# A change to a kernel

A Trainium2 kernel in raw Bass. Each change is traced through the code before it is run; then its result is given, and at the end why.

## The inputs

From the reference program:

~~~python
kernel_name = 'mk_conv_preact_d4_conv_nchw64_r2_196aa5'
~~~

The reference program's inputs, by name, type and shape:

~~~text
x: float32 [4, 32, 64, 64]
L0_conv_W: float32 [1, 1, 9216, 16]
L0_conv_pw: float32 [16, 32, 1, 1]
L0_conv_pb: float32 [16]
L0_conv_cw: float32 [16, 16, 3, 3]
L0_conv_cb: float32 [16]
L1_conv_weights: float32 [32, 32, 9]
L1_conv_tap_offsets: float32 [9, 2]
L2_conv_gk1: float32 [4, 16, 32, 4, 4]
L2_conv_gk2: float32 [4, 1, 16, 1, 1]
L2_conv_w1: float32 [4, 32, 32, 3, 3]
L2_conv_b1: float32 [4, 32]
L2_conv_gamma1: float32 [4, 32]
L2_conv_beta1: float32 [4, 32]
L2_conv_w2: float32 [4, 32, 32, 3, 3]
L2_conv_b2: float32 [4, 32]
L2_conv_gamma2: float32 [4, 32]
L2_conv_beta2: float32 [4, 32]
L3_conv_w1: float32 [10, 32, 32, 3, 3]
L3_conv_w2: float32 [10, 32, 32, 3, 3]
L3_conv_alpha: float32 [10]
L3_conv_bn1_gamma: float32 [32]
L3_conv_bn1_beta: float32 [32]
L3_conv_bn1_mean: float32 [32]
L3_conv_bn1_var: float32 [32]
L3_conv_bn2_gamma: float32 [32]
L3_conv_bn2_beta: float32 [32]
L3_conv_bn2_mean: float32 [32]
L3_conv_bn2_var: float32 [32]
~~~

## The kernel

This version passes the check below. Parts that the changes do not touch are left out, as marked.

~~~python
from contextlib import ExitStack
import concourse.bass as bass
from concourse import mybir
F32 = mybir.dt.float32
F32R = mybir.dt.float32r
I32 = mybir.dt.int32
ALU = mybir.AluOpType
ACT = mybir.ActivationFunctionType
AX = mybir.AxisListType
B, C, H, W = 4, 32, 64, 64
P = B * C
PIX = H * W
E0 = 16
NE = 4
NM = 10
TAPS = 9
PW = W + 2
PH = 68
CH = 512
NCH = PIX // CH
CR = CH // W
EPS = 1e-5
SPAN = 2 * PW + 2
S0 = CH + SPAN - 2
TAIL = H * PW - NCH * CH
CROWS = 8
PROWS = 14
REP = H - CROWS + 1
QI = CROWS + 2
NIMG = PH * PW
NPIX = B * PIX
WIN = 3
FAR = H + 1
FROWS = 2 * FAR + H + 1
FCOLS = 2 * FAR + PW + 1
# ... lines 36 to 39 left out
HALVES = ((6, 27), (27, H - 1 - PROWS))
def span(g):
    return max(g - 1, 0), max(1 - g, 0), W - abs(g - 1)
PB, CB, B1, G1, BE1, B2, G2, BE2 = 0, 1, 2, 3, 4, 5, 9, 13
N1G, N1B, N1M, N1V, N2G, N2B, N2M, N2V, AL, DY, DX = 17, 18, 19, 20, 21, 22, 23, 24, 25, 35, 44
NPAR = 53
def build(nc, x, w0, pw, cw, w1, w2a, w2b, w3a, w3b, par, out):
    ctx = ExitStack()
    with ctx:
        cursor = [nc.sbuf_base]
        def sb(name, shape, dt=F32, at=None):
            size = 4
            for n in shape[1:]:
                size *= n
            size = -(-size // 32) * 32
            if at is None:
                at = -(-cursor[0] // 32) * 32
                cursor[0] = at + size
            return nc.alloc_sbuf_tensor_at(name, shape, dt, offset=at), at, at + size
        def sem(name):
            return ctx.enter_context(nc.semaphore(name))
        X = sb("X", [P, PIX])[0]
        U, u_at, _ = sb("U", [P, PIX])
        IMG = sb("IMG", [P, PH * PW])[0]
        PAR = sb("PAR", [P, NPAR])[0]
        ST = sb("ST", [P, NCH, 6])[0]
        MV = sb("MV", [P, 2])[0]
        VE = sb("VE", [P, 1])[0]
        RS = sb("RS", [P, 1])[0]
        NMR = sb("NMR", [P, 1])[0]
        MHALF = sb("MHALF", [P, 4])[0]
        WE = sb("WE", [P, 4, C])[0]
        W1R = sb("W1R", [P, C, TAPS])[0]
        CO = sb("CO", [P, 4, TAPS])[0]
        CX = sb("CX", [P, TAPS])[0]
        XG = sb("XG", [P, 1])[0]
        CT = sb("CT", [P, TAPS])[0]
        OFF = sb("OFF", [P, 4, 2 * TAPS])[0]
        OFI = sb("OFI", [P, 2 * TAPS], I32)[0]
        FARN = sb("FARN", [P, 1], I32)[0]
        FC = sb("FC", [P, 4, TAPS])[0]
        INS = sb("INS", [P, 2])[0]
        WT = sb("WT", [P, C, TAPS])[0]
# ... lines 83 to 86 left out
        AVG = sb("AVG", [P, B, C])[0]
        ID = sb("ID", [P, P])[0]
        S3 = sb("S3", [P, 8])[0]
        top = cursor[0]
        HI, a, b_ = sb("HI", [P, PH * PW], F32R)
        LO = sb("LO", [P, PH * PW], F32R)[0]
        P1 = sb("P1", [P, PH * PW])[0]
        HS = [sb(f"HS{i}", [P, B, S0], F32R)[0] for i in range(2)]
        LS = [sb(f"LS{i}", [P, B, S0], F32R)[0] for i in range(2)]
        TS = [sb("TS0", [96, B, CH], F32R)[0], sb("TS1", [96, B, CH], F32R, at=u_at)[0]]
        WA = sb("WA", [P, 3, CH], F32R)[0]
        WB = sb("WB", [P, 3, CH], F32R)[0]
        WC = sb("WC", [96, CH], F32R)[0]
        PT, pt_at, _ = sb("PT", [P, 4 * CH + 64])
        RA = sb("RA", [P, 3, CH], at=pt_at)[0]
        PWB = sb("PWB", [P, 2, B, E0])[0]
        CWB = sb("CWB", [P, 6, B, E0])[0]
        PARA = sb("PARA", [P, 5, CH])[0]
        PROD = [sb(f"PROD{i}", [P, CH])[0] for i in range(2)]
        RED = [sb(f"RED{i}", [P, P])[0] for i in range(2)]
# ... lines 107 to 111 left out
        SKF, _, skf_end = sb("SK", [P, B * NIMG])
        SK = SKF[:, :].rearrange("p (b n) -> p b n", b=B)
        SH = SKF[:, 0:NE * B * QI * W].rearrange("p (e b n) -> p e b n", e=NE, b=B)
        H1 = sb("H1", [P, B, CROWS * W])[0]
        CS = sb("CS", [P, B, 7 * W])[0]
        Z = sb("Z", [P, NE, CH])[0]
        T2 = [sb(f"T2{i}", [P, CH])[0] for i in range(4)]
        RR = [sb(f"RR{i}", [P, PROWS * (W - 2)])[0] for i in range(2)]
# ... lines 120 to 124 left out
        NA = sb("NA", [P, NE, 3])[0]
        AS = sb("AS", [P, 3])[0]
        OT = [sb(f"OT{i}", [P, CH])[0] for i in range(4)]
        assert cursor[0] <= hi_end
        cursor[0] = skf_end
        FE = sb("FE", [P, FROWS * PW])[0]
        FS = sb("FS", [P, CR + 1, FCOLS])[0]
        FW = sb("FW", [P, CR + 1, W + 1])[0]
        FB = sb("FB", [P, 4, P])[0]
        assert cursor[0] <= hi_end, (cursor[0], hi_end)
        ps = [ctx.enter_context(nc.psum_tensor(f"ps{i}", [P, CH], F32)) for i in range(8)]
        x_in = [sem(f"x_in{i}") for i in range(4)]
        w_pw, w_cw, w_main, w_par, w_l1, w_l2, w_l3 = (sem(f"w_{n}") for n in ("pw", "cw", "main", "par", "l1", "l2", "l3"))
        zeroed = sem("zeroed")
# ... lines 139 to 154 left out
        pt_sb = sem("pt_sb")
        strip_hi = [sem(f"strip_hi{i}") for i in range(2)]
        strip0 = [sem(f"strip0_{i}") for i in range(2)]
        t_done = sem("t_done")
        mult_done = sem("mult_done")
        red_done = sem("red_done")
        tr_done = sem("tr_done")
# ... lines 162 to 204 left out
        sh_avg = sem("sh_avg")
        d_done = sem("d_done")
        far_known = sem("far_known")
        far_image = sem("far_image")
# ... lines 209 to 213 left out
        far_over = sem("far_over")
        def rows(ap, r, n, c=1, w=W):
            return ap[:, r * PW:(r + n) * PW].rearrange("p (r c) -> p r c", c=PW)[:, :, c:c + w]
        def hidden_copy(e, g):
            pixel0, col0, width = span(g)
            src = H1[32 * e:32 * e + 32, :, :].rearrange("p b (r c) -> p b r c", c=W)[:, :, :, pixel0:pixel0 + width]
            dst = SH[32 * g:32 * g + 32, e, :, W:(1 + CROWS) * W].rearrange("p b (r c) -> p b r c", c=W)[:, :, :, col0:col0 + width]
            return dst, src
        block = ctx.enter_context(nc.Block())
        @block.sync
        def _(sp):
# ... lines 225 to 236 left out
            def stack_hi(s, half, n):
                m = n + 2 * PW
                for b in range(B):
                    for g in range(3):
                        sp.dma_start(HS[half][32 * g:32 * g + 32, b, 0:m].bitcast(F32),
                                     HI[32 * b:32 * b + 32, bass.ds(s * CH + g, m)].bitcast(F32)).then_inc(strip_hi[half], 16)
            def stack_lo(s, half, n):
                m = n + 2 * PW
                for b in range(B):
                    for g, stack in enumerate((HS, LS)):
                        sp.dma_start(stack[half][96:128, b, 0:m].bitcast(F32),
                                     LO[32 * b:32 * b + 32, bass.ds(s * CH + g, m)].bitcast(F32)).then_inc(strip0[half], 16)
            def stack_third(s, half, n):
                for b in range(B):
                    for dy in range(3):
                        sp.dma_start(TS[half][32 * dy:32 * dy + 32, b, 0:n].bitcast(F32),
                                     LO[32 * b:32 * b + 32, bass.ds(s * CH + dy * PW + 2, n)].bitcast(F32)).then_inc(strip0[half], 16)
            def repeat_hi(half, n, count):
                m = n + 2 * PW
                sp.wait_ge(strip_hi[half], 16 * 12 * count)
                sp.dma_start(LS[half][0:96, :, 0:m].bitcast(F32), HS[half][0:96, :, 0:m].bitcast(F32)).then_inc(strip0[half], 16)
            for half in range(2):
                sp.wait_ge(hi_done, half + 2)
                stack_hi(half, half, CH)
                sp.wait_ge(lo_done, half + 2)
                stack_lo(half, half, CH)
                if half:
                    sp.wait_ge(lo_done, NCH)
                    sp.wait_ge(pw_done, NCH)
                stack_third(half, half, CH)
                repeat_hi(half, CH, 1)
            with sp.Fori(1, 4) as it:
                for half in range(2):
                    sp.wait_ge(t_done, 32 * it - 16 + 16 * half)
                    stack_hi(2 * it + half, half, CH)
                    stack_lo(2 * it + half, half, CH)
                    stack_third(2 * it + half, half, CH)
                    repeat_hi(half, CH, it + 1)
            sp.wait_ge(t_done, 16 * 7)
            stack_hi(NCH, 0, TAIL)
            stack_lo(NCH, 0, TAIL)
            stack_third(NCH, 0, TAIL)
            repeat_hi(0, TAIL, 5)
            def copy_rows(img, groups, r0, r1, ready):
                n = (r1 - r0 - 1) * PW + W
                for b in range(B):
                    for g in range(groups):
                        a = r0 * PW
                        sp.dma_start(SK[32 * g:32 * g + 32, b, a:a + n], img[32 * b:32 * b + 32, a + g:a + g + n]).then_inc(ready, 16)
            sp.wait_ge(img_v, 2)
            sp.wait_ge(img_a, 2)
            copy_rows(IMG, 4, 19, 43, part1[0])
            sp.wait_ge(img_v, 3)
            sp.wait_ge(img_a, 3)
            copy_rows(IMG, 4, 43, 67, part1[1])
            sp.wait_ge(img_v, 5)
            sp.wait_ge(img_a, 5)
            copy_rows(IMG, 3, 18, 42, part3[0])
            sp.wait_ge(img_v, 6)
            sp.wait_ge(img_a, 6)
            copy_rows(IMG, 3, 42, 66, part3[1])
            for i, (r0, r1, k) in enumerate(((0, 18, 3), (18, 42, 6), (42, 66, 8))):
                sp.wait_ge(g_done, k)
# ... lines 300 to 306 left out
        def _(gp):
            n = [0]
            def step(ins):
                n[0] += 1
                ins.then_inc(pstep, 1)
                gp.wait_ge(pstep, n[0])
            gp.memset(PWB[:, :, :, :], 0.0).then_inc(zeroed, 1)
            gp.memset(CWB[:, :, :, :], 0.0).then_inc(zeroed, 1)
            gp.memset(P1[:, :], 0.0).then_inc(zeroed, 1)
            for m in (HI, LO, IMG):
                gp.memset(m[:, 0:PW + 1].bitcast(F32), 0.0).then_inc(zeroed, 1)
                gp.memset(m[:, PW + W + 1:(H + 1) * PW + W + 1].bitcast(F32).rearrange("p (r c) -> p r c", c=PW)[:, :, 0:PW - W], 0.0).then_inc(zeroed, 1)
                gp.memset(m[:, (H + 1) * PW + 1:PH * PW].bitcast(F32), 0.0).then_inc(zeroed, 1)
            gp.memset(MHALF[:, :], -0.5).then_inc(zeroed, 1)
            step(gp.memset(ID[:, :], 0.0))
            step(gp.affine_select(out=ID[:, :], in_=ID[:, :], compare_op=ALU.not_equal, fill=1.0, base=0,
                                  pattern=[[-1, P]], channel_multiplier=1))
            for w in (W2A[96:128, :, :], W2B[96:128, :, :, :], W3A[96:128, :], W3B[96:128, :]):
                gp.memset(w, 0.0).then_inc(zeroed, 1)
            gp.wait_ge(zeroed, 17)
            def rstd(k):
                gp.wait_ge(var_ready, k)
                gp.tensor_tensor(RS[:, :], VE[:, :], MHALF[:, 0:1], ALU.pow).then_inc(rstd_ready, 1)
                gp.wait_ge(rstd_ready, k)
            rstd(1)
            for k in range(NCH):
                gp.wait_ge(hi_done, k + 1)
                gp.tensor_tensor(rows(LO, 1 + k * CR, CR), U[:, k * CH:(k + 1) * CH].rearrange("p (r c) -> p r c", c=W),
                                 rows(HI, 1 + k * CR, CR).bitcast(F32), ALU.subtract).then_inc(lo_done, 1)
            step(gp.memset(AVG[:, :, :], 0.0))
            for b in range(B):
# ... lines 338 to 343 left out
            lim, flo, fra, ins_ = (OFF[:, i, :] for i in range(4))
            step(gp.tensor_scalar(lim, off, float(-FAR), float(FAR), ALU.max, ALU.min))
            step(gp.tensor_copy(OFI[:, :], lim))
            step(gp.tensor_copy(flo, OFI[:, :]))
# ... lines 348 to 407 left out
            def clear_pads(last):
                gp.memset(SK[:, :, 0:PW], 0.0).then_inc(sk_pads, 1)
                sk = SK[:, :, PW:19 * PW].rearrange("p b (r c) -> p b r c", c=PW)
                gp.memset(sk[:, :, :, 0:1], 0.0).then_inc(sk_pads, 1)
                gp.memset(sk[:, :, :, W - last:W], 0.0).then_inc(sk_pads, 1)
            gp.wait_ge(t_done, 132)
            clear_pads(2)
            rstd(2)
            gp.wait_ge(far_known, 1)
            far = gp.value_load(FARN[0:1, 0:1], min_val=0, max_val=1)
            with gp.If(far > 0):
                gp.wait_ge(far_over, 1)
            for m in (CS[:, :, :], IMG2[:, :]):
                gp.memset(m, 0.0).then_inc(zeroed, 1)
            gp.wait_ge(c1_done, NCH)
            for e in range(NE):
                gp.memset(SH[:, e, :, 0:W], 0.0).then_inc(zeroed, 1)
            rstd(3)
            sh = SH[:, :, :, :].rearrange("p e b (r c) -> p (e b) r c", c=W)
            gp.memset(SH[96:128, :, :, :], 0.0).then_inc(zeroed, 1)
            gp.wait_ge(zeroed, 24)
            gp.memset(sh[0:96, :, QI - 1, :], 0.0).then_inc(zeroed, 1)
            gp.wait_ge(zeroed, 25)
            gp.memset(sh[0:96, :, :, 0], 0.0).then_inc(zeroed, 1)
            gp.wait_ge(zeroed, 26)
            gp.memset(sh[0:96, :, :, W - 1], 0.0).then_inc(zeroed, 1)
            gp.wait_ge(zeroed, 27)
            gp.wait_ge(bm_ready, 1)
            gp.tensor_tensor(Q2[:, 7, 1:2], Q2[:, 7, 0:1], MHALF[:, 0:1], ALU.pow).then_inc(bm_done, 1)
# ... lines 437 to 458 left out
        def _(act):
            act.wait_ge(zeroed, 2)
            for b in range(B):
                act.dma_start(PWB[32 * b:32 * b + 32, :, b, :], pw).then_inc(w_pw, 16)
            for b in range(B):
                act.dma_start(CWB[16 * b:16 * b + 16, 0:3, b, :], cw[:, 0, :, :]).then_inc(w_cw, 16)
                act.dma_start(CWB[64 + 16 * b:80 + 16 * b, 0:3, b, :], cw[:, 1, :, :]).then_inc(w_cw, 16)
                act.dma_start(CWB[16 * b:16 * b + 16, 3:6, b, :], cw[:, 2, :, :]).then_inc(w_cw, 16)
            act.wait_ge(zeroed, 13)
            for k in range(NCH):
                act.wait_ge(u0_done, k + 1)
                act.activation(rows(HI, 1 + k * CR, CR), U[:, k * CH:(k + 1) * CH].rearrange("p (r c) -> p r c", c=W), ACT.Copy).then_inc(hi_done, 1)
            for k in range(NCH):
                act.wait_ge(pw_done, k + 1)
# ... lines 473 to 475 left out
                for d in range(2):
                    p = slice(64 * d, 64 * d + 64)
                    act.activation(rows(P1[p, :], 1 - d + k * CR, CR), src[p, :].rearrange("p (r c) -> p r c", c=W), ACT.Relu,
                                   bias=PAR[p, PB:PB + 1]).then_inc(p1_done, 1)
            for q in range(4):
                act.wait_ge(para_done, q + 1)
                act.activation(PARA[:, q, :], ps[4 + q % 2][:, :], ACT.Identity, bias=PAR[:, CB:CB + 1]).then_inc(para_sb, 1)
            act.wait_ge(para_done, 5)
            act.activation(PARA[0:64, 4, 0:TAIL], ps[4][0:64, 0:TAIL], ACT.Identity, bias=PAR[0:64, CB:CB + 1]).then_inc(para_sb, 1)
            with act.Fori(0, 4) as it:
                for half in range(2):
                    act.wait_ge(tr_done, 8 * it + 4 * half + 4)
                    act.activation(P1[:, bass.ds(it * 2 * CH + half * CH, CH)], ps[4 + half][:, :], ACT.Copy).then_inc(d_done, 1)
            act.wait_ge(tr_done, 33)
            act.activation(P1[:, NCH * CH:NCH * CH + TAIL], ps[4][:, 0:TAIL], ACT.Copy).then_inc(d_done, 1)
            def norm(out_ap, k0, k1, p=slice(0, P), c0=0, c1=W):
                return act.activation(out_ap, X[p, k0 * W:k1 * W].rearrange("p (r c) -> p r c", c=W)[:, :, c0:c1], ACT.Identity,
                                      bias=NMR[p, 0:1], scale=RS[p, 0:1])
            def image_and_stack(base, groups, first_rows, share, own):
                act.wait_ge(coef_ready, base)
                for k in (3, 5):
                    norm(rows(IMG, 1 + k * CR, CR), k * CR, (k + 1) * CR).then_inc(img_a, 1)
                act.wait_ge(sk_pads, 3 if groups == 4 else 6)
                for n, (r0, r1) in enumerate(((0, first_rows), (first_rows, first_rows + CR))):
                    for b, g in share:
                        pixel0, col0, width = span(g)
                        ins = norm(SK[32 * g:32 * g + 32, b, (1 + r0) * PW:(1 + r1) * PW].rearrange("p (r c) -> p r c", c=PW)[:, :, col0:col0 + width],
                                   r0, r1, slice(32 * b, 32 * b + 32), pixel0, pixel0 + width)
                    ins.then_inc(own, 1)
                    if n == 0:
                        norm(rows(IMG, 1 + 7 * CR, CR), 7 * CR, 8 * CR).then_inc(img_a, 1)
            image_and_stack(1, 4, CR + 2, SHARE4_A, e1_a)
            act.wait_ge(coef_ready, 2)
            act.wait_ge(zeroed, 19)
            for b, g in SHARE3_A:
                pixel0, col0, width = span(g)
# ... lines 512 to 519 left out
            act.wait_ge(h1_a, 2)
            act.wait_ge(zeroed, 27)
            for e in range(NE):
                act.activation(*hidden_copy(e, 0), ACT.Copy).then_inc(sh_a, 1)
            act.wait_ge(sh2_ready, 1)
            for e in range(NE):
# ... lines 526 to 542 left out
            act.wait_ge(wl3_ready, 1)
            act.wait_ge(zeroed, 19)
            for k in range(NCH):
                act.wait_ge(c3_done, k + 1)
# ... lines 547 to 552 left out
        def _(pe):
            pe.wait_ge(w_pw, 64)
            for k in range(NCH):
                pe.wait_ge(u0_done, k + 1)
                if k >= 2:
                    pe.wait_ge(p1_done, 2 * (k - 1))
                pe.matmul(ps[6 + k % 2][:, :], PWB[:, :, :, :], U[:, k * CH:(k + 1) * CH], start=True, stop=True).then_inc(pw_done, 1)
            pe.wait_ge(w_cw, 192)
            for q in range(5):
                pe.wait_ge(p1_done, min(4 * q + 6, 16))
                if q >= 2:
                    pe.wait_ge(para_sb, q - 1)
                n = CH if q < 4 else TAIL
                for i in range(6):
                    for h in range(2 if q < 4 else 1):
                        a = (2 * q + h) * CH + i % 3 + (0 if i < 3 else 2 * PW)
                        ins = pe.matmul(ps[4 + q % 2][64 * h:64 * h + 64, 0:n], CWB[:, i, :, :], P1[:, a:a + n],
                                        start=(i == 0), stop=(i == 5))
                ins.then_inc(para_done, 1)
            for q in range(5):
                pe.wait_ge(para_sb, q + 1)
                if q >= 2:
                    pe.wait_ge(pt_sb, q - 1)
                k = P if q < 4 else 64
                for t in range(4 if q < 4 else 1):
                    ins = pe.transpose(ps[6 + q % 2][:, t * P:t * P + k], PARA[0:k, q, t * P:(t + 1) * P], ID[0:k, 0:k])
                ins.then_inc(pt_done, 1)
            def tile(half, t, b):
                px = lambda s, off, k=P: s[half][0:k, b, off + t * P:off + (t + 1) * P]
                for dy in range(3):
                    pe.matmul(ps[b][:, :], px(HS, dy * PW), WA[:, dy, :], start=(dy == 0), stop=False)
                    pe.matmul(ps[b][:, :], px(LS, dy * PW), WB[:, dy, :], start=False, stop=False)
                pe.matmul(ps[b][:, :], px(TS, 0, 96), WC[:, :], start=False, stop=True).then_inc(t_done, 1)
            def back(half, t, g, strip, first=False):
                pe.wait_ge(red_done, 4 * g + 4)
                if t == 0 and not first:
                    pe.wait_ge(d_done, strip - 1)
                pe.transpose(ps[4 + half][:, t * P:(t + 1) * P], RED[t % 2][:, :], ID[:, :]).then_inc(tr_done, 1)
            def block0(it, first):
                for half in range(2):
                    pe.wait_ge(strip0[half], 16 * 21 * (it + 1))
                    for t in range(4):
                        g = it * 8 + 4 * half + t
                        for b in range(B):
                            if not (first and 4 * half + t == 0):
                                pe.wait_ge(mult_done, 4 * g + b - 3)
                            tile(half, t, b)
                        if t > 0:
                            back(half, t - 1, g - 1, 2 * it + half, first)
                        elif not (first and half == 0):
                            back(1 - half, 3, g - 1, 0)
            pe.wait_ge(wsplit, 4)
            block0(0, True)
            with pe.Fori(1, 4) as it:
                block0(it, False)
            pe.wait_ge(strip0[0], 16 * 21 * 5)
            for b in range(B):
                pe.wait_ge(mult_done, 4 * 32 + b - 3)
                tile(0, 0, b)
            back(1, 3, 31, 7)
            back(0, 0, 32, 8)
            def conv(k, wt, slots, done):
                for y in range(slots):
                    for b in range(B):
                        ins = pe.matmul(ps[k % 4][32 * b:32 * b + 32, :], wt(y), rows(SK[:, b, :], k * CR + y, CR, 0),
                                        start=(y == 0), stop=(y == slots - 1))
                ins.then_inc(done, 1)
            def engine_rows(k, ev, ea):
                if k < 2:
                    pe.wait_ge(ev, k + 1)
                    pe.wait_ge(ea, k + 1)
            pe.wait_ge(far_known, 1)
            far = pe.value_load(FARN[0:1, 0:1], min_val=0, max_val=1)
            with pe.If(far > 0):
                with pe.Fori(0, TAPS) as tap:
                    with pe.Fori(0, NCH) as k:
                        pe.wait_ge(far_window, tap * NCH + k + 1)
                        for s in range(4):
# ... lines 631 to 655 left out
            for i, q in ((0, 0), (1, 2)):
                pe.wait_ge(bm_ready, 2 + i)
                pe.matmul(ps[4][:, 8 * i:8 * i + NE], AVG[:, :, :], Q2[:, q, :], start=True, stop=True).then_inc(sh_avg, 1)
            pe.wait_ge(wl3_ready, 1)
            for k in range(NCH):
# ... lines 661 to 666 left out
            for k in range(NCH):
                if k in (0, 2, 5):
                    pe.wait_ge(part4[(k + 1) // 3], 16 * 12)
                pe.wait_ge(g_done, min(5 + k, NCH))
                if k >= 4:
                    pe.wait_ge(t4_done, k - 3)
                conv(k, lambda y: W3B[:, 32 * y:32 * y + 32], 3, c4_done)
        @block.vector
        def _(ve):
            n = [0]
            def step(ins):
                n[0] += 1
                ins.then_inc(vstep, 1)
                ve.wait_ge(vstep, n[0])
            def coefs(k):
                step(ve.bn_aggr(MV[:, :], ST[:, :, :]))
                ve.tensor_scalar(VE[:, :], MV[:, 1:2], EPS, None, ALU.add).then_inc(var_ready, 1)
                ve.wait_ge(rstd_ready, k)
                ins = ve.scalar_tensor_tensor(NMR[:, :], MV[:, 0:1], -1.0, RS[:, :], ALU.mult, ALU.mult)
                if k > 1:
                    ins.then_inc(coef_ready, 1)
# ... lines 688 to 699 left out
            ve.tensor_copy(WB[96:128, :, :], WA[32:64, :, :]).then_inc(wsplit, 1)
            for dy in range(3):
                ins = ve.tensor_copy(WC[32 * dy:32 * dy + 32, :], WA[64:96, dy, :])
            ins.then_inc(wsplit, 1)
            ve.wait_ge(wsplit, 4)
            for q in range(5):
                ve.wait_ge(pt_done, q + 1)
                n_pt = CH if q < 4 else 64
                ve.tensor_copy(PT[:, q * CH:q * CH + n_pt], ps[6 + q % 2][:, 0:n_pt]).then_inc(pt_sb, 1)
            ve.wait_ge(pt_sb, 5)
            def reduce(half, t, b, m):
                ve.wait_ge(mult_done, m + 1)
                ve.tensor_reduce(RED[t % 2][:, 32 * b:32 * b + 32], PROD[b % 2][:, :].rearrange("p (o e) -> p o e", e=E0), AX.X, ALU.add).then_inc(red_done, 1)
            def finish_chunk(k):
                ve.wait_ge(d_done, k + 2)
                xs = X[:, bass.ds(k * CH, CH)].rearrange("p (r c) -> p r c", c=W)
                d = P1[:, bass.ds(k * (CR * PW), CR * PW)].rearrange("p (r c) -> p r c", c=PW)[:, :, 0:W]
                ve.tensor_tensor(xs, d, xs, ALU.add).then_inc(x1_done, 1)
                ve.wait_ge(x1_done, k + 1)
                ve.bn_stats(ST[:, bass.ds(k, 1), :], xs).then_inc(st_done, 1)
            def product(t, b, m, pt):
                ve.wait_ge(t_done, m + 1)
                if not isinstance(m, int) or m >= 2:
                    ve.wait_ge(red_done, m - 1)
                ve.tensor_tensor(PROD[b % 2][:, :].rearrange("p (o e) -> p o e", e=E0), ps[b][:, :].rearrange("p (o e) -> p o e", e=E0),
                                 PT[:, pt].rearrange("p (a e) -> p a e", a=1).broadcast_to([P, C, E0]), ALU.mult).then_inc(mult_done, 1)
            def block0(it, first):
                for half in range(2):
                    for t in range(4):
                        g = it * 8 + 4 * half + t
                        for b in range(B):
                            m = 4 * g + b
                            product(t, b, m, bass.ds(it * CH + t * P + half * 64 + b * E0, E0))
                            if b > 0:
                                if b == 1 and not (first and half == 0 and t < 2):
                                    ve.wait_ge(tr_done, g - 1)
                                reduce(half, t, b - 1, m - 1)
                            elif not (first and half == 0 and t == 0):
                                reduce(half, (t - 1) % 4, 3, m - 1)
                        if t == 1 and not first:
                            finish_chunk(2 * it + half - 2)
            block0(0, True)
            with ve.Fori(1, 4) as it:
                block0(it, False)
            for b in range(B):
                product(0, b, 128 + b, slice(4 * CH + b * E0, 4 * CH + (b + 1) * E0))
                if b == 1:
                    ve.wait_ge(tr_done, 31)
                reduce(0, 0 if b else 3, (b - 1) % 4, 127 + b)
            reduce(0, 0, 3, 131)
            finish_chunk(6)
            finish_chunk(7)
            ve.wait_ge(st_done, NCH)
            def norm(out_ap, k0, k1, p=slice(0, P), c0=0, c1=W):
                return ve.tensor_scalar(out_ap, X[p, k0 * W:k1 * W].rearrange("p (r c) -> p r c", c=W)[:, :, c0:c1],
                                        MV[p, 0:1], RS[p, 0:1], ALU.subtract, ALU.mult)
            def image_and_stack(groups, first_rows, share, own, whole):
                for k in (2, 4):
                    norm(rows(IMG, 1 + k * CR, CR), k * CR, (k + 1) * CR).then_inc(img_v, 1)
                ve.wait_ge(sk_pads, 3 if groups == 4 else 6)
                for n, (r0, r1) in enumerate(((0, first_rows), (first_rows, first_rows + CR))):
                    for b, g in share:
                        pixel0, col0, width = span(g)
                        ins = norm(SK[32 * g:32 * g + 32, b, (1 + r0) * PW:(1 + r1) * PW].rearrange("p (r c) -> p r c", c=PW)[:, :, col0:col0 + width],
                                   r0, r1, slice(32 * b, 32 * b + 32), pixel0, pixel0 + width)
                    ins.then_inc(own, 1)
                    if n == 0:
                        norm(rows(IMG, 1 + 6 * CR, CR), 6 * CR, 7 * CR).then_inc(img_v, 1)
                if whole:
                    norm(rows(IMG, 1, 2 * CR), 0, 2 * CR).then_inc(img_v, 1)
            coefs(2)
            image_and_stack(4, CR + 2, SHARE4_V, e1_v, False)
# ... lines 772 to 777 left out
            with ve.If(far > 0):
# ... lines 779 to 784 left out
                with ve.Fori(0, TAPS) as tap:
# ... lines 786 to 793 left out
                    with ve.Fori(0, NCH) as k:
                        ve.wait_ge(far_weights, tap + 1)
                        ve.tensor_copy(FS[:, :, FAR + 1:FAR + 1 + PW],
                                       FE[:, bass.ds((row0 + k * CR) * PW, (CR + 1) * PW)].rearrange("p (r c) -> p r c", c=PW)).then_inc(far_strip, 1)
                        ve.wait_ge(far_strip, tap * NCH + k + 1)
                        ve.tensor_copy(FW[:, :, :], FS[:, :, bass.ds(col0 + 1, W + 1)]).then_inc(far_window, 1)
                        ve.wait_ge(far_conv, tap * NCH + k + 1)
                        xs = X[:, bass.ds(k * CH, CH)]
# ... lines 802 to 811 left out
            coefs(3)
            ve.wait_ge(zeroed, 19)
            for b, g in SHARE3_V:
                pixel0, col0, width = span(g)
# ... lines 816 to 832 left out
            for b in (0, 2):
                step(ve.tensor_scalar(H1[:, b, 0:5 * W], ps[b][:, 0:5 * W], Q2[:, 7, 2:3], Q2[:, 7, 3:4], ALU.mult, ALU.add))
                ve.tensor_scalar(H1[:, b, 0:5 * W], H1[:, b, 0:5 * W], 0.0, None, ALU.max).then_inc(h1_v, 1)
            ve.tensor_scalar(H1[:, :, 5 * W:CROWS * W], Q2[:, 7, 3:4].rearrange("p (a c) -> p a c", a=1).broadcast_to([P, B, 3 * W]), 0.0, None, ALU.max).then_inc(h1_v, 1)
            ve.wait_ge(h1_v, 3)
            ve.wait_ge(h1_a, 2)
            ve.wait_ge(zeroed, 27)
            for e in range(NE):
                for g in (1, 2):
# ... lines 842 to 909 left out
            for k in range(NCH):
# ... lines 911 to 913 left out
                ve.scalar_tensor_tensor(T2[k % 4][:, :].rearrange("p (r c) -> p r c", c=W), ps[k % 4][:, :].rearrange("p (r c) -> p r c", c=W),
                                        S3[:, 2:3], rows(IMG, 1 + k * CR, CR), ALU.mult, ALU.add).then_inc(t4_done, 1)
def kernel(**inputs):
    import numpy as np
# ... lines 918 to 920 left out
    col = lambda a: np.tile(a, P // a.size).reshape(P, 1)
    row = lambda a: np.broadcast_to(a.reshape(1, -1), (P, a.size))
    eo = lambda a: np.tile(a.T, (B, 1))
# ... lines 924 to 943 left out
    for name, a in arrays.items():
        ins['in_' + name] = np.ascontiguousarray(a)
        args.append(nc.dram_tensor('in_' + name, a.shape, F32, kind="ExternalInput").ap())
    args.append(nc.dram_tensor("out_x", (P, PIX), F32, kind="ExternalOutput").ap())
# ... lines 948 to 951 left out
~~~

## The check

Each version is built for the chip and then run in the instruction-level simulator with its race detector on. The run must end, and the outputs must be finite and agree with the reference within bounds. A version can fail by a data race, a semaphore race, a deadlock, NaN or inf, wrong values, a read of memory that it has not written, or a refusal by the build. The simulator fills memory that was never written with NaN and refuses most reads of bytes that still belong to an earlier tile.

## Change 1, to the kernel above

~~~diff
--- before.py
+++ after.py
@@ -21,8 +21,15 @@
 CR = CH // W
 EPS = 1e-5
 SPAN = 2 * PW + 2
-S0 = CH + SPAN - 2
 TAIL = H * PW - NCH * CH
+NT = H * PW // P
+STRIP_T = 5
+SL = STRIP_T * P
+S0 = SL + 2 * PW
+TIT = 2 * STRIP_T
+STEPS = NT // TIT
+REST = NT - STEPS * TIT
+NDMA = 21
 CROWS = 8
 PROWS = 14
 REP = H - CROWS + 1
@@ -60,7 +67,7 @@
             return ctx.enter_context(nc.semaphore(name))
         X = sb("X", [P, PIX])[0]
         U, u_at, _ = sb("U", [P, PIX])
-        IMG = sb("IMG", [P, PH * PW])[0]
+        IMG, img_at, _ = sb("IMG", [P, PH * PW])
         PAR = sb("PAR", [P, NPAR])[0]
         ST = sb("ST", [P, NCH, 6])[0]
         MV = sb("MV", [P, 2])[0]
@@ -93,7 +100,7 @@
         P1 = sb("P1", [P, PH * PW])[0]
         HS = [sb(f"HS{i}", [P, B, S0], F32R)[0] for i in range(2)]
         LS = [sb(f"LS{i}", [P, B, S0], F32R)[0] for i in range(2)]
-        TS = [sb("TS0", [96, B, CH], F32R)[0], sb("TS1", [96, B, CH], F32R, at=u_at)[0]]
+        TS = [sb("TS0", [96, B, SL], F32R, at=img_at)[0], sb("TS1", [96, B, SL], F32R, at=u_at)[0]]
         WA = sb("WA", [P, 3, CH], F32R)[0]
         WB = sb("WB", [P, 3, CH], F32R)[0]
         WC = sb("WC", [96, CH], F32R)[0]
@@ -214,6 +221,8 @@
         far_over = sem("far_over")
         def rows(ap, r, n, c=1, w=W):
             return ap[:, r * PW:(r + n) * PW].rearrange("p (r c) -> p r c", c=PW)[:, :, c:c + w]
+        def pair_bank(pair):
+            return ps[4 + pair % 4][:, pair // 4 * 2 * P:(pair // 4 + 1) * 2 * P]
         def hidden_copy(e, g):
             pixel0, col0, width = span(g)
             src = H1[32 * e:32 * e + 32, :, :].rearrange("p b (r c) -> p b r c", c=W)[:, :, :, pixel0:pixel0 + width]
@@ -239,50 +248,52 @@
                 for b in range(B):
                     for g in range(3):
                         sp.dma_start(HS[half][32 * g:32 * g + 32, b, 0:m].bitcast(F32),
-                                     HI[32 * b:32 * b + 32, bass.ds(s * CH + g, m)].bitcast(F32)).then_inc(strip_hi[half], 16)
+                                     HI[32 * b:32 * b + 32, bass.ds(s * SL + g, m)].bitcast(F32)).then_inc(strip_hi[half], 16)
             def stack_lo(s, half, n):
                 m = n + 2 * PW
                 for b in range(B):
                     for g, stack in enumerate((HS, LS)):
                         sp.dma_start(stack[half][96:128, b, 0:m].bitcast(F32),
-                                     LO[32 * b:32 * b + 32, bass.ds(s * CH + g, m)].bitcast(F32)).then_inc(strip0[half], 16)
+                                     LO[32 * b:32 * b + 32, bass.ds(s * SL + g, m)].bitcast(F32)).then_inc(strip0[half], 16)
             def stack_third(s, half, n):
                 for b in range(B):
                     for dy in range(3):
                         sp.dma_start(TS[half][32 * dy:32 * dy + 32, b, 0:n].bitcast(F32),
-                                     LO[32 * b:32 * b + 32, bass.ds(s * CH + dy * PW + 2, n)].bitcast(F32)).then_inc(strip0[half], 16)
+                                     LO[32 * b:32 * b + 32, bass.ds(s * SL + dy * PW + 2, n)].bitcast(F32)).then_inc(strip0[half], 16)
             def repeat_hi(half, n, count):
                 m = n + 2 * PW
                 sp.wait_ge(strip_hi[half], 16 * 12 * count)
                 sp.dma_start(LS[half][0:96, :, 0:m].bitcast(F32), HS[half][0:96, :, 0:m].bitcast(F32)).then_inc(strip0[half], 16)
             for half in range(2):
                 sp.wait_ge(hi_done, half + 2)
-                stack_hi(half, half, CH)
+                stack_hi(half, half, SL)
                 sp.wait_ge(lo_done, half + 2)
-                stack_lo(half, half, CH)
+                stack_lo(half, half, SL)
                 if half:
                     sp.wait_ge(lo_done, NCH)
                     sp.wait_ge(pw_done, NCH)
-                stack_third(half, half, CH)
-                repeat_hi(half, CH, 1)
-            with sp.Fori(1, 4) as it:
+                stack_third(half, half, SL)
+                repeat_hi(half, SL, 1)
+            with sp.Fori(1, STEPS) as it:
                 for half in range(2):
-                    sp.wait_ge(t_done, 32 * it - 16 + 16 * half)
-                    stack_hi(2 * it + half, half, CH)
-                    stack_lo(2 * it + half, half, CH)
-                    stack_third(2 * it + half, half, CH)
-                    repeat_hi(half, CH, it + 1)
-            sp.wait_ge(t_done, 16 * 7)
-            stack_hi(NCH, 0, TAIL)
-            stack_lo(NCH, 0, TAIL)
-            stack_third(NCH, 0, TAIL)
-            repeat_hi(0, TAIL, 5)
+                    s = 2 * it + half
+                    sp.wait_ge(t_done, (2 * it + half - 1) * B * STRIP_T)
+                    stack_hi(s, half, SL)
+                    stack_lo(s, half, SL)
+                    stack_third(s, half, SL)
+                    repeat_hi(half, SL, it + 1)
+            sp.wait_ge(t_done, (2 * STEPS - 1) * B * STRIP_T)
+            stack_hi(2 * STEPS, 0, REST * P)
+            stack_lo(2 * STEPS, 0, REST * P)
+            stack_third(2 * STEPS, 0, REST * P)
+            repeat_hi(0, REST * P, STEPS + 1)
             def copy_rows(img, groups, r0, r1, ready):
                 n = (r1 - r0 - 1) * PW + W
                 for b in range(B):
                     for g in range(groups):
                         a = r0 * PW
                         sp.dma_start(SK[32 * g:32 * g + 32, b, a:a + n], img[32 * b:32 * b + 32, a + g:a + g + n]).then_inc(ready, 16)
+            sp.wait_ge(zeroed, 17)
             sp.wait_ge(img_v, 2)
             sp.wait_ge(img_a, 2)
             copy_rows(IMG, 4, 19, 43, part1[0])
@@ -313,17 +324,19 @@
             gp.memset(PWB[:, :, :, :], 0.0).then_inc(zeroed, 1)
             gp.memset(CWB[:, :, :, :], 0.0).then_inc(zeroed, 1)
             gp.memset(P1[:, :], 0.0).then_inc(zeroed, 1)
-            for m in (HI, LO, IMG):
+            def clear_border(m):
                 gp.memset(m[:, 0:PW + 1].bitcast(F32), 0.0).then_inc(zeroed, 1)
                 gp.memset(m[:, PW + W + 1:(H + 1) * PW + W + 1].bitcast(F32).rearrange("p (r c) -> p r c", c=PW)[:, :, 0:PW - W], 0.0).then_inc(zeroed, 1)
                 gp.memset(m[:, (H + 1) * PW + 1:PH * PW].bitcast(F32), 0.0).then_inc(zeroed, 1)
+            clear_border(HI)
+            clear_border(LO)
             gp.memset(MHALF[:, :], -0.5).then_inc(zeroed, 1)
             step(gp.memset(ID[:, :], 0.0))
             step(gp.affine_select(out=ID[:, :], in_=ID[:, :], compare_op=ALU.not_equal, fill=1.0, base=0,
                                   pattern=[[-1, P]], channel_multiplier=1))
             for w in (W2A[96:128, :, :], W2B[96:128, :, :, :], W3A[96:128, :], W3B[96:128, :]):
                 gp.memset(w, 0.0).then_inc(zeroed, 1)
-            gp.wait_ge(zeroed, 17)
+            gp.wait_ge(zeroed, 14)
             def rstd(k):
                 gp.wait_ge(var_ready, k)
                 gp.tensor_tensor(RS[:, :], VE[:, :], MHALF[:, 0:1], ALU.pow).then_inc(rstd_ready, 1)
@@ -412,6 +425,8 @@
                 gp.memset(sk[:, :, :, W - last:W], 0.0).then_inc(sk_pads, 1)
             gp.wait_ge(t_done, 132)
             clear_pads(2)
+            clear_border(IMG)
+            gp.wait_ge(zeroed, 17)
             rstd(2)
             gp.wait_ge(far_known, 1)
             far = gp.value_load(FARN[0:1, 0:1], min_val=0, max_val=1)
@@ -464,7 +479,7 @@
                 act.dma_start(CWB[16 * b:16 * b + 16, 0:3, b, :], cw[:, 0, :, :]).then_inc(w_cw, 16)
                 act.dma_start(CWB[64 + 16 * b:80 + 16 * b, 0:3, b, :], cw[:, 1, :, :]).then_inc(w_cw, 16)
                 act.dma_start(CWB[16 * b:16 * b + 16, 3:6, b, :], cw[:, 2, :, :]).then_inc(w_cw, 16)
-            act.wait_ge(zeroed, 13)
+            act.wait_ge(zeroed, 10)
             for k in range(NCH):
                 act.wait_ge(u0_done, k + 1)
                 act.activation(rows(HI, 1 + k * CR, CR), U[:, k * CH:(k + 1) * CH].rearrange("p (r c) -> p r c", c=W), ACT.Copy).then_inc(hi_done, 1)
@@ -482,12 +497,15 @@
                 act.activation(PARA[:, q, :], ps[4 + q % 2][:, :], ACT.Identity, bias=PAR[:, CB:CB + 1]).then_inc(para_sb, 1)
             act.wait_ge(para_done, 5)
             act.activation(PARA[0:64, 4, 0:TAIL], ps[4][0:64, 0:TAIL], ACT.Identity, bias=PAR[0:64, CB:CB + 1]).then_inc(para_sb, 1)
-            with act.Fori(0, 4) as it:
-                for half in range(2):
-                    act.wait_ge(tr_done, 8 * it + 4 * half + 4)
-                    act.activation(P1[:, bass.ds(it * 2 * CH + half * CH, CH)], ps[4 + half][:, :], ACT.Copy).then_inc(d_done, 1)
-            act.wait_ge(tr_done, 33)
-            act.activation(P1[:, NCH * CH:NCH * CH + TAIL], ps[4][:, 0:TAIL], ACT.Copy).then_inc(d_done, 1)
+            with act.Fori(0, STEPS) as it:
+                for pair in range(STRIP_T):
+                    act.wait_ge(tr_done, it * TIT + 2 * pair + 2)
+                    act.activation(P1[:, bass.ds(it * 2 * SL + pair * 2 * P, 2 * P)], pair_bank(pair), ACT.Copy).then_inc(d_done, 1)
+            for pair in range(2):
+                g = STEPS * TIT + 2 * pair
+                n = min(2, NT - g)
+                act.wait_ge(tr_done, g + n)
+                act.activation(P1[:, g * P:(g + n) * P], pair_bank(pair)[:, 0:n * P], ACT.Copy).then_inc(d_done, 1)
             def norm(out_ap, k0, k1, p=slice(0, P), c0=0, c1=W):
                 return act.activation(out_ap, X[p, k0 * W:k1 * W].rearrange("p (r c) -> p r c", c=W)[:, :, c0:c1], ACT.Identity,
                                       bias=NMR[p, 0:1], scale=RS[p, 0:1])
@@ -583,34 +601,31 @@
                     pe.matmul(ps[b][:, :], px(HS, dy * PW), WA[:, dy, :], start=(dy == 0), stop=False)
                     pe.matmul(ps[b][:, :], px(LS, dy * PW), WB[:, dy, :], start=False, stop=False)
                 pe.matmul(ps[b][:, :], px(TS, 0, 96), WC[:, :], start=False, stop=True).then_inc(t_done, 1)
-            def back(half, t, g, strip, first=False):
+            def back(j, g, it=0):
                 pe.wait_ge(red_done, 4 * g + 4)
-                if t == 0 and not first:
-                    pe.wait_ge(d_done, strip - 1)
-                pe.transpose(ps[4 + half][:, t * P:(t + 1) * P], RED[t % 2][:, :], ID[:, :]).then_inc(tr_done, 1)
-            def block0(it, first):
-                for half in range(2):
-                    pe.wait_ge(strip0[half], 16 * 21 * (it + 1))
-                    for t in range(4):
-                        g = it * 8 + 4 * half + t
-                        for b in range(B):
-                            if not (first and 4 * half + t == 0):
-                                pe.wait_ge(mult_done, 4 * g + b - 3)
-                            tile(half, t, b)
-                        if t > 0:
-                            back(half, t - 1, g - 1, 2 * it + half, first)
-                        elif not (first and half == 0):
-                            back(1 - half, 3, g - 1, 0)
+                if j % 2 == 0 and not (isinstance(it, int) and it == 0):
+                    pe.wait_ge(d_done, STRIP_T * (it - 1) + j // 2 + 1)
+                pe.transpose(pair_bank(j // 2)[:, j % 2 * P:(j % 2 + 1) * P], RED[j % 2][:, :], ID[:, :]).then_inc(tr_done, 1)
+            def block0(it, tiles, first=False):
+                for j in range(tiles):
+                    half, t = j // STRIP_T, j % STRIP_T
+                    g = it * TIT + j
+                    if t == 0:
+                        pe.wait_ge(strip0[half], 16 * NDMA * (it + 1))
+                    for b in range(B):
+                        if not (first and j == 0):
+                            pe.wait_ge(mult_done, 4 * g + b - 3)
+                        tile(half, t, b)
+                    if j > 0:
+                        back(j - 1, g - 1, it)
+                    elif not first:
+                        back(TIT - 1, g - 1)
             pe.wait_ge(wsplit, 4)
-            block0(0, True)
-            with pe.Fori(1, 4) as it:
-                block0(it, False)
-            pe.wait_ge(strip0[0], 16 * 21 * 5)
-            for b in range(B):
-                pe.wait_ge(mult_done, 4 * 32 + b - 3)
-                tile(0, 0, b)
-            back(1, 3, 31, 7)
-            back(0, 0, 32, 8)
+            block0(0, TIT, True)
+            with pe.Fori(1, STEPS) as it:
+                block0(it, TIT)
+            block0(STEPS, REST)
+            back(REST - 1, NT - 1, STEPS)
             def conv(k, wt, slots, done):
                 for y in range(slots):
                     for b in range(B):
@@ -705,50 +720,47 @@
             for q in range(5):
                 ve.wait_ge(pt_done, q + 1)
                 n_pt = CH if q < 4 else 64
-                ve.tensor_copy(PT[:, q * CH:q * CH + n_pt], ps[6 + q % 2][:, 0:n_pt]).then_inc(pt_sb, 1)
+                n_h, n_t = (2, 4) if q < 4 else (1, 1)
+                ve.tensor_copy(PT[:, q * CH:q * CH + n_pt].rearrange("p (h t x) -> p t h x", h=n_h, t=n_t),
+                               ps[6 + q % 2][:, 0:n_pt].rearrange("p (t h x) -> p t h x", h=n_h, t=n_t)).then_inc(pt_sb, 1)
             ve.wait_ge(pt_sb, 5)
-            def reduce(half, t, b, m):
+            def reduce(j, b, m):
                 ve.wait_ge(mult_done, m + 1)
-                ve.tensor_reduce(RED[t % 2][:, 32 * b:32 * b + 32], PROD[b % 2][:, :].rearrange("p (o e) -> p o e", e=E0), AX.X, ALU.add).then_inc(red_done, 1)
+                ve.tensor_reduce(RED[j % 2][:, 32 * b:32 * b + 32], PROD[b % 2][:, :].rearrange("p (o e) -> p o e", e=E0), AX.X, ALU.add).then_inc(red_done, 1)
             def finish_chunk(k):
-                ve.wait_ge(d_done, k + 2)
+                ve.wait_ge(d_done, 2 * k + 3)
                 xs = X[:, bass.ds(k * CH, CH)].rearrange("p (r c) -> p r c", c=W)
                 d = P1[:, bass.ds(k * (CR * PW), CR * PW)].rearrange("p (r c) -> p r c", c=PW)[:, :, 0:W]
                 ve.tensor_tensor(xs, d, xs, ALU.add).then_inc(x1_done, 1)
                 ve.wait_ge(x1_done, k + 1)
                 ve.bn_stats(ST[:, bass.ds(k, 1), :], xs).then_inc(st_done, 1)
-            def product(t, b, m, pt):
+            def product(b, g):
+                m = 4 * g + b
                 ve.wait_ge(t_done, m + 1)
                 if not isinstance(m, int) or m >= 2:
                     ve.wait_ge(red_done, m - 1)
+                para = PT[:, bass.ds(g * (B * E0) + b * E0, E0)]
                 ve.tensor_tensor(PROD[b % 2][:, :].rearrange("p (o e) -> p o e", e=E0), ps[b][:, :].rearrange("p (o e) -> p o e", e=E0),
-                                 PT[:, pt].rearrange("p (a e) -> p a e", a=1).broadcast_to([P, C, E0]), ALU.mult).then_inc(mult_done, 1)
-            def block0(it, first):
-                for half in range(2):
-                    for t in range(4):
-                        g = it * 8 + 4 * half + t
-                        for b in range(B):
-                            m = 4 * g + b
-                            product(t, b, m, bass.ds(it * CH + t * P + half * 64 + b * E0, E0))
-                            if b > 0:
-                                if b == 1 and not (first and half == 0 and t < 2):
-                                    ve.wait_ge(tr_done, g - 1)
-                                reduce(half, t, b - 1, m - 1)
-                            elif not (first and half == 0 and t == 0):
-                                reduce(half, (t - 1) % 4, 3, m - 1)
-                        if t == 1 and not first:
-                            finish_chunk(2 * it + half - 2)
-            block0(0, True)
-            with ve.Fori(1, 4) as it:
-                block0(it, False)
-            for b in range(B):
-                product(0, b, 128 + b, slice(4 * CH + b * E0, 4 * CH + (b + 1) * E0))
-                if b == 1:
-                    ve.wait_ge(tr_done, 31)
-                reduce(0, 0 if b else 3, (b - 1) % 4, 127 + b)
-            reduce(0, 0, 3, 131)
-            finish_chunk(6)
-            finish_chunk(7)
+                                 para.rearrange("p (a e) -> p a e", a=1).broadcast_to([P, C, E0]), ALU.mult).then_inc(mult_done, 1)
+            def block0(it, tiles, finish, first=False):
+                for j in range(tiles):
+                    g = it * TIT + j
+                    for b in range(B):
+                        product(b, g)
+                        if b > 0:
+                            if b == 1 and not (first and j < 2):
+                                ve.wait_ge(tr_done, g - 1)
+                            reduce(j, b - 1, 4 * g + b - 1)
+                        elif not (first and j == 0):
+                            reduce((j - 1) % 2, 3, 4 * g - 1)
+                    if j in finish:
+                        finish_chunk(finish[j])
+            block0(0, TIT, {8: 0}, True)
+            with ve.Fori(1, STEPS) as it:
+                block0(it, TIT, {3: 2 * it - 1, 8: 2 * it})
+            block0(STEPS, REST, {0: 2 * STEPS - 1, 1: 2 * STEPS})
+            reduce(REST - 1, 3, 4 * NT - 1)
+            finish_chunk(NCH - 1)
             ve.wait_ge(st_done, NCH)
             def norm(out_ap, k0, k1, p=slice(0, P), c0=0, c1=W):
                 return ve.tensor_scalar(out_ap, X[p, k0 * W:k1 * W].rearrange("p (r c) -> p r c", c=W)[:, :, c0:c1],
~~~

### Trace

1. The diff, in order.
- Constants: NT=4224/128=33, STRIP_T=5, SL=640, S0=640+132=772, TIT=10, STEPS=3, REST=3, NDMA=21.
- TS0 moves onto IMG, TS1 stays on U; both are now [96,4,640]. HS and LS widen through S0.
- `pair_bank` spreads transposes over ps[4..7], 256 columns a pair.
- sync: strips of 640, new t_done thresholds, and a new wait zeroed>=17 before `copy_rows`.
- gpsimd: IMG border clearing is postponed; its wait 17 becomes 14, and scalar's wait 13 becomes 10.
- scalar: P1 copies go pair by pair, with d_done rising to 17.
- tensor: `back` and `block0` are rewritten.
- vector: PT is permuted, and product, reduce and finish_chunk are re-indexed.

2. Space. S0 was 644. Each HS/LS tensor grows from 10304 to 12352 bytes, so four add 8192. TS0 frees 4*512*4=8192. All sizes are multiples of 32, so WA and everything behind it keep their addresses. TS0 and TS1 need 10240 bytes each; IMG has 17952 and U has 16384. The overlay lines 107-111 are left out, but the total is unchanged.

3. Does TS0 on IMG collide with IMG's users? The printed early users were the border memsets, and these now follow `gp.wait_ge(t_done, 132)`, when every tile has read TS0. Interior writes follow coefs(2), behind the last product's t_done wait. `clear_border(IMG)` writes the borders and norm writes columns 1..64 of rows 1..64, which are disjoint. `copy_rows` reads the pads after zeroed>=17. No collision in the printed lines.

4. Count of zeroed: 3 + 6 borders + MHALF = 10, + 4 weights = 14, + IMG's 3 = 17. CS and IMG2 give 19, four SH memsets 23, and SH[96:128] 24. The later waits 19, 24 and 27 still match. ACT's wait 10 covers the HI and LO borders. A zeroed wait in left-out lines 225-236 or 688-699 cannot be checked.

5. Strip reads. Strip 0 reads HI up to 640+132+2=774. hi_done>=2 means rows through 16, elements below 1122. Strip 1 ends at 1414; hi_done>=3 covers 1650. Later strips follow lo_done>=8. The last starts at 3840 and ends at 3840+384+134=4358, below 4488. Its write width 516 fits S0. TS1 on U still waits for lo_done and pw_done 8.

6. Strip refill. Strip 2 waits t_done 20, strip 3 waits 40, strip 5 waits 80 and strip 6 waits 100; each is the end of the strip two earlier. DMAs per strip: 12 hi, 8 lo + 12 third + 1 repeat = 21. The tail waits strip_hi at 16*12*4, and PE waits strip0 at 16*21*4; half 0 has strips 0, 2, 4 and 6, so four. PE operands reach 132+512+128=772, exactly S0.

7. PT order. PSUM column t*128+h*64+x goes to q*512+h*256+t*64+x = 64*(8q+4h+t)+x, which is 64g+x. For q=4 this is 2048..2111, inside 2112. The copy is three free dimensions from PSUM to SBUF on VectorE, a legal route.

8. RED and products. TIT is even, so j%2 equals g%2. `tr_done >= g-1` protects the RED slot used at g-2. PE's `mult_done >= 4g+b-3` means product 4(g-1)+b is done, which frees ps[b].

9. Does finish_chunk deadlock or read early? Chunk k needs 528(k+1) elements, or ceil of that over 256 copies: 3, 5, 7 and finally 15, 17, which equals 2k+3. At it=1 j=3, chunk 1 needs d_done 5, so tr_done 10; transpose 9 follows tile 10 and needs red_done 40, already issued. At g=31, chunk 6 needs d_done 15, so tr_done 30, again behind. The final two copies wait tr_done 32 and 33. No cycle. The `gp.wait_ge(t_done, 132)` implies mult_done>=128, so the chunks of low P1 elements are finished before the pads are written, should SK overlap them.

10. First use of ps[6] and ps[7] by `back`: VE waits pt_sb 5 before any product, and back waits red_done, so the PT reads are over. ps[4] and ps[5] were released by para_sb 5.

11. PSUM banks in the loop. Pairs 0..3 use ps[4..7] columns 0:256; pair 4 uses ps[4] columns 256:512. So pairs 0 and 4 share ps[4] on all partitions. The Trainium skill's PSUM page says to guard by bank and quadrant, not address: disjoint columns of one bank still collide between TensorE and ScalarE. First direction: can PE write pair 4 (j=8) while ACT reads pair 0? `back(8)` waits only d_done 5*it, or nothing at it=0, but also red_done 4g+4. The last reduce of j=8 is issued after `finish_chunk(2*it)`, which waited d_done 4it+3: 3, 7, 11. Pair 0 is copy 5it+1: 1, 6, 11. The vector wait closes this direction on all three trips.

12. The other direction: can PE write pair 0 of the next trip while ACT reads pair 4 of this one? At it=1, `back(0, 10, 1)` waits `d_done >= 5*(1-1)+0+1` = 1. Pair 4 of trip 0 is copy 5. The red_done>=44 wait needs reduce(0,3) for g=10. VE has by then waited only d_done 3, in finish_chunk(0); finish_chunk(1), with d_done 5, comes at j=3. The tr_done waits follow PE, not ACT. The mult_done waits carry nothing more from ACT. So ACT's read of ps[4] columns 256:512, released at tr_done 10, is unordered with PE's transpose into ps[4] columns 0:128.

13. Other trips. At it=2, back(0) waits 6, and VE has waited 7, from chunk 2; pair 4 of trip 1 is copy 10. At the tail, back(0,30,3) waits 11, and chunk 5 at j=0 gives 13; pair 4 of trip 2 is copy 15. The gap recurs each time. The former code filled a whole bank, copied it, and waited for that copy before reusing the bank. A full tile of matmuls normally separates the two accesses in time, but no semaphore does. The bytes are disjoint, so values would be right unless the bank rule is applied.

14. Weighing. Strip refills, IMG reuse, the PT layout and chunk counts close in the printed lines. The remaining fault is ps[4]: PE write of pair 0 against ACT read of the previous trip's pair 4, first at g=10, missing order on every schedule though overlap is only possible. If conflicts are judged by bank and order, the version should fail there as a data race; if only by bytes or actual overlap, it would pass. The forecast leans to the bank conflict.

Verdict before the run: it fails with a data race (chance of passing: 42 in 100).

### Result

The version failed with a data race.

~~~text
PsumBankConflict: PSUM bank conflict (core 0): PE WRITE(ps4) and the earlier Activation READ(ps4) both use PSUM bank 4, partitions 0-31, and nothing orders them: the earlier instruction is Activation instruction #50 and engine PE is only synchronized with Activation instructions through #48.
Prior Instruction I-1370 : ACT Activation out=[dt.float32@P1_80_set:R[Activation_tmp_1368][[4488, 128], [1, 256]]] in=[dt.float32@ps4_set+256:[[512, 128], [1, 256]], 0, 1, 0] func=ActivationFunctionType.Copy  update:S[d_done]++1
Current Instruction I-2039 :  PE Matmult wait:S[d_done]>=R[PE_tmp_2036] out=[dt.float32@ps4_set:[[512, 128], [1, 128]]] in=[dt.float32@ID_76_set:[[128, 128], [1, 128]], dt.float32@RED0_97_set:[[128, 128], [1, 128]]] start_tensor_calc=True stop_tensor_calc=True is_transpose=True tile_size=(128, 128) tile_position=(0, 0)  update:S[tr_done]++1
~~~

## Trying a fix

Steps 11 to 13 found it. The message's PE WRITE(ps4) is `back(0, 10, 1)`; Activation #50, reading at ps4+256, is copy 5 of trip 0, while PE is synchronized only through #48, copy 3. The wait asks for 1 and must ask for 5.

~~~diff
--- before.py
+++ after.py
@@ -605,5 +605,6 @@
                 pe.wait_ge(red_done, 4 * g + 4)
                 if j % 2 == 0 and not (isinstance(it, int) and it == 0):
-                    pe.wait_ge(d_done, STRIP_T * (it - 1) + j // 2 + 1)
+                    prior = STRIP_T if j == 0 else j // 2 + 1
+                    pe.wait_ge(d_done, STRIP_T * (it - 1) + prior)
                 pe.transpose(pair_bank(j // 2)[:, j % 2 * P:(j % 2 + 1) * P], RED[j % 2][:, :], ID[:, :]).then_inc(tr_done, 1)
             def block0(it, tiles, first=False):
~~~

At j=0 the wait becomes `STRIP_T * it`: 5, 10 and, in the tail, 15, so every copy out of ps[4] precedes the write. Copy 5*it needs tr_done 10*it, already issued by `back(TIT - 1, g - 1)`, so no deadlock arises. The opposite direction, pair 4 after pair 0, stays closed by `finish_chunk` waits of 3, 7 and 11. Counts and space do not change. A hidden fault in the overlays or the left-out lines is the main risk. Chance of passing: 84 in 100.

The patched version passed the check.

The run confirms that `STRIP_T * it` at j=0 is enough order for this check; the patched version was not run on a chip. The patch cures the fault: PE now waits for copies 5, 10 and 15. It gives up the overlap of `back` at j=0 with the previous trip's pair 4 copy. A vector-engine wait for the same counts before the last reduce of j=0 would also serve. The opposite direction still rests on `finish_chunk`.

## Why change 1 failed

The deciding rule, from the message and the Trainium skill's PSUM page, is order per bank and quadrant, whatever the columns. Before the change, each strip filled one bank, one copy emptied it, and `back` at t == 0 waited `strip - 1` copies, which included that bank's last read.

On a chip the missing order is real: if PE and ACT overlap there, the page gives a collision error and mostly wrong reads. That overlap was not run.

The trace in hindsight. The forecast before the failing run was right. Step 12 decided it: `d_done` 1 from the tensor wait, 3 through the vector engine, 5 needed. Step 13 recounts correctly too: 7 against 10 in trip 2, and 13 against 15 in the tail. Step 11's closure of the opposite direction holds: 3, 7, 11 against 1, 6, 11.

Steps 2, 3 and 4 lean on left-out lines for the overlays, IMG's other users and further `zeroed` waits. Step 9's remark about SK over P1 also rests on an unprinted layout. The result settles step 14's doubt whether banks or bytes are judged: disjoint columns did not save the pair. The patched version keeps the strip, PT and IMG changes and passed with them.

To carry over. When a rotation of PSUM outputs has more entries than banks, check every pair sharing a bank in both directions, the loop wrap included. Each write must be ordered after the last read of that bank by any other engine in the quadrants it writes, not only after the last read of the same columns. Its own wait can give that order, or a chain through another engine, as `finish_chunk` does for pair 4.
